# A change to a kernel

A Trainium2 kernel in raw Bass for eight cores. Each change is traced through the code before it is run; then its result is given, and at the end why.

## The inputs

From the reference program:

~~~python
kernel_name = 'mk_vit_tower_d1_tok_img2048_r4_9c4b92'
~~~

The reference program's inputs, by name, type and shape, before any split over the cores:

~~~text
x: float32 [16, 192, 64, 2]
L0_tok_log_dt: float32 [192]
L0_tok_B_ri: float32 [192, 64, 2]
L0_tok_inv_A_real: float32 [192, 64]
L0_tok_A_imag: float32 [192, 64]
L0_attn_qk_w: float32 [512, 512]
L0_attn_vg_w: float32 [1024, 512]
L0_attn_o_w: float32 [512, 512]
L0_attn_a_w: float32 [16, 512]
L0_attn_b_w: float32 [16, 512]
L0_attn_b_bias: float32 [16]
L0_attn_beta_bias: float32 [16]
L0_attn_A_log: float32 [16]
L0_attn_dt_bias: float32 [16]
L0_attn_q_conv_w: float32 [256, 1, 4]
L0_attn_k_conv_w: float32 [256, 1, 4]
L0_attn_v_conv_w: float32 [512, 1, 4]
L0_ffn_gate_up_packed: int32 [2816, 64]
L0_ffn_gate_up_scales: float16 [4, 2816]
L0_ffn_down_packed: int32 [512, 176]
L0_ffn_down_scales: float16 [11, 512]
~~~

## The kernel

This version passes the check below. Parts that the changes do not touch are left out, as marked.

~~~python
import math
from contextlib import ExitStack
import concourse.bass as bass
from concourse import mybir
F32 = mybir.dt.float32
F16 = mybir.dt.float16
F8 = mybir.dt.float8e4
I32 = mybir.dt.int32
ALU = mybir.AluOpType
ACT = mybir.ActivationFunctionType
X = mybir.AxisListType.X
CORES = 8
P = 128
B = 2
T = 192
C = 512
N = 64
H, DK, DV = 16, 16, 32
TC = P // B
NCH = T // TC
SUB = 16
NS = TC // SUB
HH, H8 = 2, 8
U = B * HH
KC = C // P
TAPS = 4
HIST = TAPS - 1
NM = 8
FF = 1408
KF = FF // P
DOWN_FIRST = 6
FG = 2 * FF
NA, NB = 16, 32
HT = T // 2
TP = 16
PC = TC // (2 * TP)
R_POWERS = ((1, 2), (2, 4), (3, 8), (4, 16))
L_POWERS = ((5, 1), (6, 2), (7, 4), (8, 8))
DVE_LEFTS = (1,)
SAMPLES = U * NS
PAIR, COLS = 2 * SUB, 3 * 2 * SUB
# ... lines 42 to 54 left out
UP_PIECES = 4
UPW = FG // UP_PIECES
# ... lines 57 to 71 left out
UP_HALF = UPW // 2
# ... lines 73 to 75 left out
def program(nc, ins, out):
    ctx = ExitStack()
    def sb(name, shape, dt=F32):
        return ctx.enter_context(nc.sbuf_tensor(name, shape, dt))
    def sem(name):
        return ctx.enter_context(nc.semaphore(name))
    def dram(name, shape):
        return nc.dram_tensor(name, shape, F32, kind="Internal").ap()
    with ctx:
        names = {"ident": P, "pairs": 2, "by_head": SPAN, "by_row": 4 * SPAN, "lower": 2 * SUB * SUB, "taps": NM * TAPS, "pair_bias": 3}
        consts = sb("consts", [P, sum(names.values())])
        ident, pairs, by_head, by_row, lower, taps, pair_bias = (
# ... lines 88 to 90 left out
        taps = taps.rearrange("p (m q) -> p m q", q=TAPS)
# ... lines 92 to 94 left out
        wab = sb("wab", [P, KC, 2 * H])
        wgu, wdn = sb("wgu", [P, KC, FG]), sb("wdn", [P, KF, C])
        work = sb("work", [P, KF * P + 4 * P + KC * P])
        hid = work[:, 0:KF * P].rearrange("p (m r) -> p m r", r=P)
        sg = work[:, KF * P:(KF + 4) * P].rearrange("p (k n) -> p k n", k=2)
# ... lines 100 to 107 stand in the diff
        stat = sb("stat", [P, NCH, 2, 16])
        cb, cv = sb("cb", [P, NM, B, HIST + TC]), sb("cv", [P, NM, P])
        ee, yy = sb("ee", [P, C]), sb("yy", [P, C])
        gate = sb("gate", [P, KC, P])
        arena = sb("arena", [P, SAMPLES * COLS + SAMPLES * 2 * PAIR])
# ... lines 113 to 116 left out
        vt, vsb = sb("vt", [P, SAMPLES, DV]), sb("vsb", [P, 2, SAMPLES, DV])
# ... lines 118 to 122 left out
        gp = sb("gp", [P, 2, 2 * SUB])
        dec = sb("dec", [P, SUB, SUB])
        am, tm = sb("am", [P, 17 * SUB]), sb("tm", [P, 17 * SUB])
# ... lines 126 to 129 left out
        state, carry, rr = sb("state", [P, U, DV]), sb("carry", [P, 3, U, DV]), sb("rr", [P, U, DV])
        osb, norms = sb("osb", [P, SAMPLES, DV]), sb("norms", [P, 3, SAMPLES])
        of = x2T
# ... lines 133 to 137 left out
        def cut(q):
            k = q % 2
            if q < UP_PIECES:
                width, nib = UPW, flat[:, 3 * UPW + k * UPW:3 * UPW + (k + 1) * UPW]
# ... lines 142 to 148 stand in the diff
        ps = ctx.enter_context(nc.psum_tensor("ps", [P, 8, 512], F32))
        hd = dram("h_scratch", (NCH, TC, NA, B, NB))
        kkd = dram("kk_scratch", (NCH, SAMPLES, H8 // 2, SUB, 2, PAIR))
        pzd = dram("pz_scratch", (NCH, P, SUB, PZ))
        block = ctx.enter_context(nc.Block())
        def sems(prefix, names):
            return [sem(prefix + n) for n in names.split()]
# ... lines 156 to 164 stand in the diff
        v_sb = sem("v_sb")
        p_z, p_e, p_one, p_ln, p_dif, p_dec, p_mask, p_pz, p_out, p_in = sems("p_", "z e one ln dif dec mask pz out in")
        r_sol, r_key, r_z, r_zp, r_ks, r_r, r_zk, r_s, r_o = sems("r_", "sol key z zp ks r zk s o")
        o_sq, o_on, o_g, o_att, o_res = sems("o_", "sq on g att res")
        f_xn, f_xTp, f_xT, f_gu, f_sg, f_hid, f_y, f_sy, f_res, f_out = sems("f_", "xn xTp xT gu sg hid y sy res out")
# ... lines 170 to 201 left out
        def dve_order(rights, lefts, codes, normalise, take, decays, growth, spans, masks, flip, invert, start, resid, renew, output, gated, attend, hidden, down):
# ... lines 203 to 215 left out
            spans(0)
            masks(0)
            take(0, 1)
            rights(4)
# ... lines 220 to 229 stand in the diff
            resid(0, 2)
            renew(0, 2)
            resid(0, 3)
# ... lines 233 to 301 left out
        def pool_order(lefts, codes):
# ... lines 303 to 309 left out
            lefts(4)
            lefts(5)
            codes(2)
# ... lines 313 to 321 stand in the diff
            fetch(0)
            normalise(0)
# ... lines 324 to 330 stand in the diff
            take(0, 1)
            decays(0)
            growth(0)
            half(2)
            sums(0)
# ... lines 336 to 345 stand in the diff
            start(0, 0)
            start(0, 1)
            half(4)
# ... lines 349 to 355 stand in the diff
            take(1, 1)
            act_qk(1)
            growth(1)
            expand(1)
            opened(1)
# ... lines 361 to 409 left out
            down(1)
            hidden(2, 0)
            hidden(2, 1)
            hidden(2, 2)
            hidden(2, 3)
# ... lines 415 to 430 stand in the diff
            tok(3)
            start(0, 0)
# ... lines 433 to 438 stand in the diff
            ab(1)
            keys(0, 2)
            parts(0, 2)
            keys(0, 3)
            parts(0, 3)
# ... lines 444 to 508 left out
        def counted(order, names):
            before, passed = {}, dict.fromkeys(names, 0)
            def noting(name):
                def piece(*at_):
                    before[(name, *at_)] = dict(passed)
                    passed[name] += 1
                return piece
# ... lines 516 to 523 stand in the diff
            if q < UP_PIECES:
                sides = lambda a: a.rearrange("p (a n) -> p a n", a=2)
                return [(sides(wgu[:, k, :])[:, :, q * UP_HALF:(q + 1) * UP_HALF], sides(value[:, k:4 * UPW:4]), sides(scale)) for k in range(KC)]
            if q == UP_PIECES:
# ... lines 528 to 530 left out
        def decoded_before(engine, q):
            passed = DECODE[:DECODE.index(q) + 1]
            engine.wait_ge(dve_decoded, sum(DVE_TILES[p] for p in passed))
            engine.wait_ge(pool_decoded, sum(POOL_TILES[p] for p in passed))
        def sample(g, b, s):
# ... lines 536 to 541 stand in the diff
            return htok[b * TC:(b + 1) * TC, c, :].rearrange("t (a l) -> t a l", l=NB)
        units = [(g, b) for g in range(HH) for b in range(B)]
        quads = [slice(PAIR * k, PAIR * (k + 1)) for k in range(P // PAIR)]
        def conv_rows(m):
# ... lines 546 to 554 left out
        def _(sp):
# ... lines 556 to 559 left out
            for dst, name in ((wqkv, "wqkv"), (wg, "wg"), (wo, "wo")):
                sp.dma_start(dst[:], ins[name].rearrange("(k p) n -> p k n", p=P)).then_inc(weights_in, 16)
            sp.dma_start(wab[:], ins["wab"].rearrange("(k p) n -> p k n", p=P)).then_inc(weights_in, 16)
            def load_codes(q):
                k = q % 2
                words_, scale, _, _ = cut(q)
                if q in FREED_BY:
                    decoded_before(sp, FREED_BY[q])
                if q < UP_PIECES:
                    cols = slice(q * UPW, (q + 1) * UPW)
                    for half in range(2):
                        sp.dma_start(words_[half * N:(half + 1) * N], ins["gup"][:, cols]).then_inc(code_in[q], 16)
                        for g in range(KC):
                            at_ = half * N + g * 16
                            sp.dma_start(scale[at_:at_ + 16], ins["gus"][g:g + 1, cols].to_broadcast([16, UPW])).then_inc(code_in[q], 16)
                elif q == UP_PIECES:
                    sp.wait_ge(a_h, NCH * PC)
                    sp.dma_start(words_[:, 0:C], ins["dnp"][0:P, :]).then_inc(code_in[q], 16)
                    for g in range(8):
                        sp.dma_start(scale[g * 16:g * 16 + 16, 0:C], ins["dns"][g:g + 1, :].to_broadcast([16, C])).then_inc(code_in[q], 16)
                else:
                    y = q - UP_PIECES - 1
                    rest = ins["dnp"][P + 16 * y:P + 16 * y + 16, :]
                    sp.dma_start(words_[:, 0:C], rest.unsqueeze(1).to_broadcast([16, 8, C])).then_inc(code_in[q], 16)
                    sp.dma_start(scale[:, 0:C], ins["dns"][8 + y:9 + y, :].to_broadcast([P, C])).then_inc(code_in[q], 16)
            def made(c):
                sp.wait_ge(a_hsb, 2 * c + 2)
                for g in range(4 if c else 2):
                    sp.dma_start(hd[c, g::4].rearrange("q a b l -> (a b) q l"), token_rows(g)).then_inc(a_hout, 16)
            def fetch(c):
                sp.wait_ge(a_hout, 16 * 4 * (c + 1))
                for b in range(B if c else 1):
                    sp.dma_start(token_major(c, b), hd[c, :, :, b, :]).then_inc(a_hin, 16)
            def evacuate(c):
                sp.wait_ge(k_sb, HH * (c + 1))
                for k, rows_ in enumerate(quads):
                    dst = kkd[c, :, k].rearrange("n j h x -> j n (h x)")
                    sp.dma_start(dst, kksb[rows_.start:rows_.start + SUB]).then_inc(k_out, 16)
# ... lines 598 to 605 left out
            def samplewise(c):
# ... lines 607 to 609 left out
                src = pzd[c].rearrange("(n h) i x -> (h i) n x", h=H8)
                sp.dma_start(pzh[:, c % 2], src).then_inc(p_in, 16)
            def down(c):
                sp.wait_ge(f_res, c + 1)
                for b in range(B):
                    sp.dma_start(out[b, c * TC:(c + 1) * TC, :], htok[b * TC:(b + 1) * TC, c, :]).then_inc(f_out, 16)
            sp_order(made, fetch, load_codes, evacuate, pairwise, invert, samplewise, down)
            sp.wait_ge(a_hout, 16 * 4 * NCH)
# ... lines 618 to 621 left out
        def _(dve):
            count = [0]
            def go(i):
                count[0] += 1
                i.then_inc(dve_done, 1)
            def settle():
                dve.wait_ge(dve_done, count[0])
# ... lines 629 to 638 stand in the diff
            k, r, bits = expw[0], expw[1], expw[2].bitcast(I32)
            def behind(n):
                dve.wait_ge(dve_done, count[0] - n)
                return dve
            halves_ = slice(0, HT), slice(HT, 2 * HT + 1)
# ... lines 644 to 711 left out
            def squares(k):
                lo, im = power_at(k), imaginary_at(k)
                both = powers[:, lo:im + 1:im - lo, :]
                dve.wait_ge(a_pow, k) if k else None
                go(behind(1).tensor_tensor(sq2, both, both, ALU.mult))
                dve.scalar_tensor_tensor(powers[:, imaginary_at(k + 1), :], powers[:, lo, :], 2.0, powers[:, im, :], ALU.mult, ALU.mult).then_inc(a_pow, 1)
# ... lines 718 to 755 left out
            dve.wait_ge(a_pow, 8)
            settle()
            dve.tensor_tensor(first[:, 0], x1[:, 0], x2[:, 0], ALU.subtract).then_inc(a_first, 1)
            dve.scalar_tensor_tensor(first[:, 1], x1[:, 1], -1.0, x2[:, 1], ALU.mult, ALU.subtract).then_inc(a_first, 1)
            dve.wait_ge(const_in, 16 * N_CONST)
            settle()
            dve.wait_ge(a_first, 2)
            dve.tensor_tensor(pair_bias[:, 1:2], pair_bias[:, 1:2], pair_bias[:, 2:3], ALU.add).then_inc(dve_set, 1)
# ... lines 764 to 770 stand in the diff
                    at_ = power_at(k)
                    full = [P, 2, TP, m]
                    old, new = right[:, :, :, 0:m], right[:, :, :, m:2 * m]
                    cross = ee[:, 0:2 * TP * m].rearrange("p (r t j) -> p r t j", r=2, j=m)
                    go(dve.tensor_tensor(new, old, powers[:, at_, cols].unsqueeze(1).unsqueeze(3).to_broadcast(full), ALU.mult))
                    step(dve.tensor_tensor(cross, right[:, ::-1, :, 0:m], powers[:, at_ + 1:at_ + 3, cols].unsqueeze(3).to_broadcast(full), ALU.mult))
                    last = dve.tensor_tensor(new, new, cross, ALU.add)
# ... lines 778 to 785 stand in the diff
                    full = [P, 2, TP, w]
                    old, new = left[:, :, :, 0:w], left[:, :, :, w:2 * w]
                    cross = ee[:, 0:2 * TP * w].rearrange("p (r t j) -> p r t j", r=2, j=w)
# ... lines 789 to 805 stand in the diff
                    unpacking(src, spare).then_inc(unpacked, 1)
                else:
                    by = shift[:, 0:1] if q < UP_PIECES else shift[:, 1:2]
                    step(dve.tensor_scalar(nib, src, by, HIGH_NIBBLES, ALU.logical_shift_left, ALU.bitwise_and))
                    unpacking(nib, src).then_inc(unpacked, 1)
                dve.wait_ge(unpacked, DECODE.index(q) + 1)
                for tile, value, scale in coded(q)[POOL_TILES[q]:]:
                    dve.tensor_tensor(tile, value, scale, ALU.mult).then_inc(dve_decoded, 1)
# ... lines 814 to 831 left out
            def triangle(a, size):
                each = a.rearrange("p (g x) -> p g x", x=17 * 2 * size)
                at_ = [0, 17 * size, 16 * size]
                return [each[:, :, o:o + 16 * size].rearrange("p g (r q) -> p g r q", q=16)[:, :, :, 0:size] for o in at_]
            def normalise(c):
# ... lines 837 to 853 stand in the diff
            def decays(c):
                dve.wait_ge(b_zin, c + 1)
                dve.wait_ge(p_pz, c)
# ... lines 857 to 859 left out
            def growth(c):
# ... lines 861 to 866 left out
            def spans(c):
# ... lines 868 to 895 left out
            def invert(c):
# ... lines 897 to 903 left out
                turn = xm[:, 0:8].rearrange("p (g i) -> p g i", i=2)
# ... lines 905 to 933 left out
            def resid(c, s):
                n = NS * c + s
                here, by_unit, grown_k, _, decay = unit_parts(c, s)
                dve.wait_ge(p_in, 16 * (c + 1))
                dve.wait_ge(r_ks, n + 1)
                step(dve.tensor_tensor(carry[:, 0], by_unit(ps[:, 7, 0:P]), grown_k, ALU.mult))
                dve.wait_ge(v_sb, c + 1)
                dve.tensor_tensor(rr[:], carry[:, 0], vsb[:, c % 2, here, :], ALU.subtract).then_inc(r_r, 1)
                dve.wait_ge(r_s, n)
                step(dve.tensor_tensor(carry[:, 1], state[:], decay, ALU.mult))
            def renew(c, s):
# ... lines 945 to 947 left out
                dve.tensor_tensor(state[:], carry[:, 1], by_unit(ps[:, 3, 0:P]), ALU.subtract).then_inc(r_s, 1)
                step(dve.tensor_tensor(carry[:, 2], by_unit(ps[:, 3, P:2 * P]), grown_q, ALU.mult))
                dve.wait_ge(o_on, c)
                dve.tensor_tensor(osb[:, here, :], carry[:, 2], by_unit(ps[:, 3, 2 * P:3 * P]), ALU.subtract).then_inc(r_o, 1)
            def output(c):
                total, root, spare = norms[:, 0], norms[:, 1], norms[:, 2]
# ... lines 954 to 959 left out
            def gated(c):
# ... lines 961 to 965 left out
                for g in range(HH):
                    there, opened = (a[:, 2 * g:2 * g + 2, :].rearrange("p h (n i) -> p h n i", i=SUB) for a in (of, gate))
                    i = dve.tensor_tensor(there, by_sample(yy[:])[:, g], opened, ALU.mult)
                i.then_inc(o_g, 1)
            def attend(c):
                dve.wait_ge(o_att, c + 1)
                dve.tensor_tensor(htok[:, c, :], htok[:, c, :], ps[:, OUT_BANK[c], :], ALU.add).then_inc(o_res, 1)
                dve.wait_ge(o_res, c + 1)
                norm(c, 1, htok[:, c, :])
            def hidden(c, j):
# ... lines 976 to 979 left out
                dve.tensor_tensor(hid[:, m:m + w, :].rearrange("p m r -> p (m r)"), sg[:, n % 2, 0:w * P], ps[:, 4 + n % 2, 2 * P:(2 + w) * P], ALU.mult).then_inc(f_hid, 1)
            def down(c):
                st = stat[:, c, 1]
                dve.wait_ge(f_sy, c + 1)
                step(dve.tensor_scalar(st[:, 12:13], st[:, 12:13], 1.0 / C, EPS_Y / FP8_SCALE ** 4, ALU.mult, ALU.add))
                rsqrt(st[:, 13:14], st[:, 12:13], st[:, 14:15], True)
                dve.scalar_tensor_tensor(htok[:, c, :], ps[:, 6, :], st[:, 13:14], htok[:, c, :], ALU.mult, ALU.add).then_inc(f_res, 1)
# ... lines 987 to 993 stand in the diff
                i.then_inc(pool_done, 1)
            def settle():
                pool.wait_ge(pool_done, count[0])
            def step(i):
                go(i)
                settle()
            def lefts(i):
                cols = slice(i * TP, (i + 1) * TP)
# ... lines 1002 to 1008 stand in the diff
                    full = [P, 2, TP, w]
                    old, new = left[:, :, :, 0:w], left[:, :, :, w:2 * w]
                    real = powers[:, at_, cols].unsqueeze(1).unsqueeze(3).to_broadcast(full)
                    sides = powers[:, at_ + 1:at_ + 3, cols].unsqueeze(3).to_broadcast(full)
# ... lines 1013 to 1020 left out
                    step(pool.tensor_tensor(left_t[:], old[:, 0], sides[:, 1], ALU.mult))
                    pool.tensor_tensor(new[:, 1], new[:, 1], left_t[:], ALU.add).then_inc(a_left, 1)
            def codes(q):
# ... lines 1024 to 1029 stand in the diff
        @block.scalar
        def _(act):
            act.dma_start(cc[:, 0:3, :], ins["coef"]).then_inc(set_in, 16)
            act.wait_ge(sin_in, 1)
            act.activation(cc[:, 6:8, :], cc[:, 6:8, :], ACT.Sin).then_inc(sin_out, 1)
            act.wait_ge(a_pow, 4)
            act.activation(powers[:, 3:13:3, :], powers[:, 4:14:3, :], ACT.Copy, scale=-1.0).then_inc(a_neg, 1)
# ... lines 1037 to 1055 stand in the diff
                    act.dma_start(hd[c, g::4].rearrange("q a b l -> (a b) q l"), token_rows(g)).then_inc(a_hout, 16)
            def fetch(c):
                act.wait_ge(a_hout, 16 * 4 * (c + 1))
                act.dma_start(token_major(c, 1), hd[c, :, :, 1, :]).then_inc(a_hin, 16)
            def rows_used(*piece):
                n = before_act[piece]
                act.wait_ge(b_xTp, n["normalise"])
                act.wait_ge(l_sum, n["act_qk"])
                act.wait_ge(f_xTp, n["attend"])
                act.wait_ge(f_sy, n["down"])
            def normalise(c):
                st = stat[:, c, 0]
                act.wait_ge(n_scale, before_dve["normalise", c]["normalise"] + before_dve["normalise", c]["attend"] + 1)
                rows_used("normalise", c)
                act.activation(xn[:], htok[:, c, :], ACT.Identity, scale=st[:, 9:10], bias=st[:, 11:12]).then_inc(b_xn, 1)
            def turn(c):
                act.wait_ge(b_xTp, c + 1)
                act.wait_ge(b_gp, c)
                act.wait_ge(b_qkv, 2 * c)
                act.wait_ge(b_ab, c)
                act.activation(xT[:].rearrange("p k r -> p (k r)"), ps[:, 4, :], ACT.Copy).then_inc(b_xT, 1)
            def taken(c, half):
# ... lines 1078 to 1083 stand in the diff
                    act.activation(there, like(cb[:, m, :, 0:TC]), ACT.Copy, scale=taps[:, m, 0:1]).then_inc(b_tap, 1)
            def take(c, half):
                if half == 0:
                    act.wait_ge(dve_set, 1)
                    act.wait_ge(b_hist, c)
                    act.wait_ge(k_gram, HH * c)
                    act.wait_ge(k_bd, 4 * c)
                else:
                    act.wait_ge(b_vhist, c)
                    act.wait_ge(b_vadd, c)
# ... lines 1094 to 1100 stand in the diff
            def expand(c):
                act.wait_ge(b_silu, c + 1)
                if c >= 2:
                    act.wait_ge(r_zk, NS * (c - 1))
                for which in (1, 0):
                    src = cv[:, 2 * which:2 * which + 2, :].rearrange("p g (n i) -> p g n i", i=SUB)
                    for h in range(2):
                        dst = kq[:, c % 2, :, which, h * SUB:(h + 1) * SUB].rearrange("p (g n) i -> p g n i", g=HH)
                        act.activation(dst, src, ACT.Copy, scale=pairs[:, h:h + 1]).then_inc(k_bd, 1)
            def solve(c):
                act.wait_ge(p_in, 16 * (c + 1))
                act.wait_ge(r_z, HH * c)
                for h in range(2):
                    dst = tpk[:, :, 0:2 * PAIR].rearrange("p n (z x) -> p n z x", z=2)[:, :, :, h * SUB:(h + 1) * SUB]
                    src = pzh[:, c % 2, :, 0:2 * SUB].rearrange("p n (z x) -> p n z x", z=2)
                    act.activation(dst, src, ACT.Copy, scale=pairs[:, h:h + 1]).then_inc(r_sol, 1)
            def sums(c):
                act.wait_ge(l_sum, c + 1)
                act.wait_ge(p_mask, c)
                act.activation(zp[:, 2:4, :], ps[:, 5, 0:2 * SUB].rearrange("p (z i) -> p z i", z=2)[:, ::-1], ACT.Copy).then_inc(l_in, 1)
            def gates(c):
                act.wait_ge(b_ab, c + 1)
                act.wait_ge(p_pz, c)
                act.activation(zsb, ps[0:2 * H, 6, 0:P], ACT.Copy).then_inc(b_zsb, 1)
            def spread(c):
                act.wait_ge(b_zp, c + 1)
                act.wait_ge(p_z, c)
                act.activation(zp[:, 0:2, :], ps[:, 6, P:P + 2 * SUB].rearrange("p (z i) -> p z i", z=2), ACT.Copy).then_inc(b_zin, 1)
            def act_v(c):
                act.wait_ge(b_vadd, c + 1)
                if c >= 2:
                    act.wait_ge(r_r, NS * (c - 1))
                act.activation(vsb[:, c % 2], vt[:], ACT.Silu).then_inc(v_sb, 1)
            def opened(c):
                act.wait_ge(b_gp, c + 1)
                act.wait_ge(o_g, c)
                act.activation(gate[:].rearrange("p m r -> p (m r)"), ps[:, 6, :], ACT.Silu).then_inc(b_gate, 1)
            def decays(c):
                act.wait_ge(p_z, c + 1)
                act.activation(gw[:, 4:6, :], gw[:, 2:4, :], ACT.Exp).then_inc(p_e, 1)
            def growth(c):
                act.wait_ge(p_one, c + 1)
                act.activation(gw[:, 7, :], gw[:, 4, :], ACT.Ln).then_inc(p_ln, 1)
            def spans(c):
# ... lines 1145 to 1147 left out
                act.activation(gw[:, 9, :], gp[:, 0, SUB:], ACT.Exp).then_inc(p_dec, 1)
            def evacuate(c, g):
                act.wait_ge(k_out, 64 * c)
                act.wait_ge(k_gram, HH * c + g + 1)
                dst = kksb[:, g * B * NS:(g + 1) * B * NS, :].rearrange("p n (h q i) -> p n q h i", h=2, q=2)
                src = ps[:, 1 + g, :].rearrange("p (n q h i) -> p n q h i", q=2, h=2, i=SUB)
# ... lines 1154 to 1156 left out
            def start(c, g):
# ... lines 1158 to 1160 left out
                act.activation(zz[:, c % 2, g * B * NS:(g + 1) * B * NS, :].rearrange("p n x -> p (n x)"), ps[:, 1 + g, :], ACT.Copy).then_inc(r_zp, 1)
            def output(c):
# ... lines 1163 to 1165 left out
            def attend(c):
                st = stat[:, c, 1]
                act.wait_ge(n_scale, before_dve["attend", c]["normalise"] + before_dve["attend", c]["attend"] + 1)
                rows_used("attend", c)
                src = htok[:, c, :].rearrange("p (w k s) -> p k s w", k=KC, s=2)
                act.activation(xn[:].rearrange("p (k s w) -> p k s w", k=KC, s=2), src, ACT.Identity, scale=st[:, 9:10], bias=st[:, 11:12]).then_inc(f_xn, 1)
            def rotate(c):
                act.wait_ge(f_xTp, c + 1)
                act.wait_ge(f_gu, len(PAIRS) * c)
                act.activation(x2T[:].rearrange("p k r -> p (k r)"), ps[:, OUT_BANK[c], :], ACT.Copy).then_inc(f_xT, 1)
            def hidden(c, j):
# ... lines 1177 to 1181 left out
                act.activation(sg[:, n % 2, 0:w * P], ps[:, 4 + n % 2, 0:w * P], ACT.Silu, scale=FP8_SCALE).then_inc(f_sg, 1)
            def down(c):
                st = stat[:, c, 1]
# ... lines 1185 to 1191 stand in the diff
            pe.wait_ge(dve_set, 1)
            def emptied_4(*piece):
# ... lines 1194 to 1204 stand in the diff
            def emptied_6(*piece):
                n = before_pe[piece]
                pe.wait_ge(b_zsb, n["ab"])
                pe.wait_ge(b_zin, n["spread"])
                pe.wait_ge(b_gate, n["opened"])
                pe.wait_ge(o_res, min(n["attend"], IN_BANK_6))
                pe.wait_ge(f_xT, min(n["rotate"], IN_BANK_6))
                pe.wait_ge(f_res, n["down"])
            def emptied_for_attend(*piece):
# ... lines 1214 to 1216 left out
                else:
                    n = before_pe[piece]
                    pe.wait_ge(a_hsb, 2 * NCH)
                    pe.wait_ge(o_res, n["attend"])
                    pe.wait_ge(f_xT, n["rotate"])
            def transposed(dst, src, done):
                for k in range(KC):
                    i = pe.transpose(dst[:, k * P:(k + 1) * P], src[:, k * P:(k + 1) * P], ident)
                i.then_inc(done, 1)
            def product(dst, left, right, n=KC):
                for k in range(n):
# ... lines 1228 to 1242 stand in the diff
                emptied_4("normalise", c)
                transposed(ps[:, 4, :], xn[:], b_xTp)
            def project(c, half):
                pe.wait_ge(b_xT, c + 1)
                (emptied_4 if half else emptied_5)("project", c, half)
                if half == 0 and c == 0:
                    pe.wait_ge(weights_in, 16 * 4)
# ... lines 1250 to 1255 stand in the diff
                emptied_6("ab", c)
                product(ps[0:2 * H, 6, 0:P], lambda k: wab[:, k, :], lambda k: xT[:, k, :]).then_inc(b_ab, 1)
            def spread(c):
                pe.wait_ge(b_zsb, c + 1)
                emptied_6("spread", c)
# ... lines 1261 to 1266 left out
            def opened(c):
                emptied_6("opened", c)
                pe.wait_ge(weights_in, 16 * 4)
                pe.wait_ge(b_xT, c + 1)
# ... lines 1271 to 1273 left out
            def sums(c):
                pe.wait_ge(l_sq, c + 1)
                emptied_5("sums", c)
                for s in range(NS):
                    for u, (g, b) in enumerate(units):
                        at_ = g * P + b * TC + s * SUB
                        src = sq[:].rearrange("p (z x) -> p z x", z=2)[:, :, at_:at_ + SUB]
                        i = pe.matmul(ps[32 * u:32 * u + 32, 5, 0:2 * SUB], by_head[:, EARLY - H8 * s:SPAN - H8 * s], src, start=(s == 0), stop=(s == NS - 1))
                i.then_inc(l_sum, 1)
            def gram(c):
                pe.wait_ge(r_zp, HH * c)
                pe.wait_ge(b_silu, c + 1)
                pe.wait_ge(k_bd, 4 * (c + 1))
                for g in range(HH):
                    for b in range(B):
                        for s in range(NS):
                            for rows_ in quads:
                                n, at_ = sample(g, b, s), (b * NS + s) * 2 * PAIR
# ... lines 1292 to 1294 left out
            def start(c, g):
# ... lines 1296 to 1298 left out
                for at_ in range(B * NS):
                    n = g * B * NS + at_
                    for rows_ in quads:
                        i = pe.matmul(ps[rows_, 1 + g, at_ * 2 * PAIR:(at_ + 1) * 2 * PAIR], tpk[rows_, n, 0:PAIR], tpk[rows_, n, PAIR:], start=True, stop=True)
                i.then_inc(r_z, 1)
            def tiles(s):
                return [(u, u * NS + s, rows_) for u in range(U) for rows_ in quads]
            def keys(c, s):
# ... lines 1307 to 1312 stand in the diff
                pe.wait_ge(r_o, n)
                for u, at_, rows_ in tiles(s):
                    pe.matmul(ps[rows_, 3, P + u * DV:P + (u + 1) * DV], kq[rows_, c % 2, at_, 0], state[rows_, u], start=True, stop=True)
            def parts(c, s):
                n = NS * c + s
                pe.wait_ge(r_r, n + 1)
# ... lines 1319 to 1324 left out
            def warm(i):
                pe.wait_ge(r_r, before_pe["warm", i]["keys"])
                for _ in range(WARM):
                    pe.matmul(ps[:, 7, P:2 * P], ident, ident, start=True, stop=True)
            def attend(c):
                pe.wait_ge(o_g, c + 1)
                emptied_for_attend("attend", c)
                product(ps[:, OUT_BANK[c], :], lambda k: of[:, k, :], lambda k: wo[:, k, :]).then_inc(o_att, 1)
            def rotate(c):
# ... lines 1334 to 1336 left out
            def hidden(c, j):
# ... lines 1338 to 1344 left out
                for a, first in enumerate((0, FF)):
                    for e in range(w):
                        at_ = first + (m + e) * P
                        i = product(ps[:, 4 + n % 2, (2 * a + e) * P:(2 * a + e + 1) * P], lambda k: wgu[:, k, at_:at_ + P], lambda k: x2T[:, k, :])
                i.then_inc(f_gu, 1)
            def down_first(c):
# ... lines 1351 to 1354 left out
                for k in range(DOWN_FIRST):
                    pe.matmul(ps[:, 6, :], hid[:, k, :], wdn[:, k, :], start=(k == 0), stop=False)
            def down(c):
                pe.wait_ge(f_hid, len(PAIRS) * (c + 1))
# ... lines 1359 to 1365 stand in the diff
    from concourse.bass_utils import run_bass_kernel_spmd as run
    nc = bacc.Bacc("TRN2", target_bir_lowering=False, num_devices=CORES, dynamic_dma_scratch_size=1024)
    x = np.asarray(inputs["x"])
    g = {k[3:]: np.asarray(v) for k, v in inputs.items() if k.startswith("L0_")}
# ... lines 1370 to 1396 left out
    conv = np.concatenate([g["attn_q_conv_w"], g["attn_k_conv_w"], g["attn_v_conv_w"][lanes]]).reshape(NM, P, TAPS).transpose(1, 0, 2).reshape(P, NM * TAPS)
# ... lines 1398 to 1409 left out
~~~

## The check

Each version is built for the chip and then run in the instruction-level simulator with its race detector on. The run must end, and the outputs must be finite and agree with the reference within bounds. A version can fail by a data race, a semaphore race, a deadlock, NaN or inf, wrong values, a read of memory that it has not written, or a refusal by the build. The simulator fills memory that was never written with NaN and refuses most reads of bytes that still belong to an earlier tile. The race detector takes semaphore waits and drains, with what follows from them, as order. Queue order serves between TensorE's matmuls and transposes, except in the row-tile case below; on another engine it does not order a compute instruction's write after an earlier compute instruction's read, whatever the distance. It also counts as data races, when nothing orders them, two engines on one PSUM bank and 32-partition quadrant, reads included; two matmuls from different row tiles of one tiling mode into one bank and quadrant; and two Pool instructions in which different Q7 cores both read or both write the same 16 partitions, the cores being counted from each operand's start partition. A wait on an engine's compute instruction covers its earlier compute instructions. Most reads of SBUF or PSUM bytes last written under another tensor's name are refused, padding included.

## Change 1, to the kernel above

~~~diff
--- before.py
+++ after.py
@@ -100,8 +100,7 @@
         x2T = work[:, (KF + 4) * P:].rearrange("p (k r) -> p k r", r=P)
         powers = sb("powers", [P, 26, HT])
         first = sb("first", [P, 2, HT, B])
-        right, left = sb("right", [P, 2, TP, NB]), sb("left", [P, 2, TP, NA * B])
-        padded = sb("padded", [P, 2, TP, 2, NB])
+        rights_, lefts_ = sb("right", [P, 2, 2, TP, NB]), sb("left", [P, 2, 2, TP, NA * B])
         left_t = sb("left_t", [P, TP, NA])
         htok, xn, xT = sb("htok", [P, NCH, C]), sb("xn", [P, C]), sb("xT", [P, KC, P])
         hsb, sq = sb("hsb", [P, C]), xn
@@ -142,7 +141,7 @@
                 code_, scale_ = flat[:, k * UPW:(k + 1) * UPW], flat[:, 2 * UPW + k * UPW // 2:2 * UPW + (k + 1) * UPW // 2]
             else:
                 width = C
-                own = padded[:].rearrange("p r t h l -> p (r t h l)") if q == UP_PIECES else work
+                own = rights_[:].rearrange("p k r t l -> p (k r t l)") if q == UP_PIECES else work
                 code_, scale_ = own[:, k * C:(k + 1) * C], own[:, 2 * C + k * C // 2:2 * C + (k + 1) * C // 2]
                 nib = own[:, 3 * C:4 * C]
             return code_.bitcast(I32), scale_.bitcast(F16), nib.bitcast(I32), width
@@ -156,9 +155,9 @@
         const_in, weights_in, exp_in, set_in, x_in, dve_set, sin_in, sin_out = sems("", "const_in weights_in exp_in set_in x_in dve_set sin_in sin_out")
         code_in = [sem("code_in%d" % q) for q in range(len(TILES))]
         unpacked, dve_decoded, pool_decoded = (sem(n) for n in ("unpacked", "dve_decoded", "pool_decoded"))
-        a_pow, a_neg, a_first, a_zero, a_right, a_left, a_pad, a_h, a_hsb, a_hout, a_hin = sems("a_", "pow neg first zero right left pad h hsb hout hin")
+        a_pow, a_neg, a_first, a_right, a_left, a_turn, a_h, a_hsb, a_hout, a_hin = sems("a_", "pow neg first right left turn h hsb hout hin")
         n_scale = sem("n_scale")
-        b_xn, b_xTp, b_xT, b_qkv, b_cb, b_tap, b_conv, b_silu, b_hist, b_vadd, b_vhist = sems("b_", "xn xTp xT qkv cb tap conv silu hist vadd vhist")
+        b_xn, b_xTp, b_xT, b_qkv, b_cb, b_tap, b_conv, b_silu, b_hist, b_vadd, b_vhist, b_diag, b_mixed = sems("b_", "xn xTp xT qkv cb tap conv silu hist vadd vhist diag mixed")
         b_ab, b_zsb, b_zp, b_zin, b_gp, b_gate = sems("b_", "ab zsb zp zin gp gate")
         l_sq, l_sum, l_in = sems("l_", "sq sum in")
         k_bd, k_gram, k_sb, k_out, k_in, k_t = sems("k_", "bd gram sb out in t")
@@ -220,10 +219,10 @@
             invert(0)
             codes(6)
             codes(2)
-            resid(0, 0)
             start(0)
             normalise(1)
             rights(5)
+            resid(0, 0)
             renew(0, 0)
             resid(0, 1)
             renew(0, 1)
@@ -313,9 +312,9 @@
             codes(7)
             codes(3)
             codes(4)
-        def act_order(pad, half, made, fetch, normalise, turn, take, act_qk, expand, solve, sums, gates, spread, act_v, opened, decays, growth, spans, evacuate, start, output, attend, rotate, hidden, down):
-            pad(0)
-            pad(1)
+        def act_order(diagonals, half, made, fetch, normalise, turn, take, act_qk, expand, solve, sums, gates, spread, act_v, opened, decays, growth, spans, evacuate, start, output, attend, rotate, hidden, down):
+            diagonals(0)
+            diagonals(1)
             half(0)
             half(1)
             made(0)
@@ -324,7 +323,6 @@
             turn(0)
             take(0, 0)
             gates(0)
-            pad(2)
             spread(0)
             act_qk(0)
             expand(0)
@@ -336,10 +334,8 @@
             evacuate(0, 0)
             spans(0)
             evacuate(0, 1)
-            pad(3)
             act_v(0)
             half(3)
-            pad(4)
             opened(0)
             solve(0)
             normalise(1)
@@ -349,7 +345,6 @@
             turn(1)
             gates(1)
             output(0)
-            pad(5)
             spread(1)
             take(1, 0)
             decays(1)
@@ -415,16 +410,17 @@
             hidden(2, 4)
             hidden(2, 5)
             down(2)
-        def pe_order(tok, normalise, project, ab, spread, opened, sums, gram, start, keys, parts, attend, rotate, hidden, down_first, down, warm):
+        def pe_order(tok, normalise, project, conv, ab, spread, opened, sums, gram, start, keys, parts, attend, rotate, hidden, down_first, down, warm):
             tok(0)
             tok(1)
             normalise(0)
             project(0, 0)
+            conv(0)
             ab(0)
             spread(0)
             project(0, 1)
+            conv(1)
             tok(2)
-            keys(0, 0)
             sums(0)
             opened(0)
             gram(0)
@@ -433,6 +429,7 @@
             start(0, 1)
             tok(4)
             normalise(1)
+            keys(0, 0)
             parts(0, 0)
             keys(0, 1)
             parts(0, 1)
@@ -516,8 +513,8 @@
             order(*(noting(name) for name in names))
             return before
         before_dve = counted(dve_order, ("rights", "lefts", "codes", "normalise", "take", "decays", "growth", "spans", "masks", "flip", "invert", "start", "resid", "renew", "output", "gated", "attend", "hidden", "down"))
-        before_act = counted(act_order, ("pad", "half", "made", "fetch", "normalise", "turn", "take", "act_qk", "expand", "solve", "sums", "gates", "spread", "act_v", "opened", "decays", "growth", "spans", "evacuate", "start", "output", "attend", "rotate", "hidden", "down"))
-        before_pe = counted(pe_order, ("tok", "normalise", "project", "ab", "spread", "opened", "sums", "gram", "start", "keys", "parts", "attend", "rotate", "hidden", "down_first", "down", "warm"))
+        before_act = counted(act_order, ("diagonals", "half", "made", "fetch", "normalise", "turn", "take", "act_qk", "expand", "solve", "sums", "gates", "spread", "act_v", "opened", "decays", "growth", "spans", "evacuate", "start", "output", "attend", "rotate", "hidden", "down"))
+        before_pe = counted(pe_order, ("tok", "normalise", "project", "conv", "ab", "spread", "opened", "sums", "gram", "start", "keys", "parts", "attend", "rotate", "hidden", "down_first", "down", "warm"))
         def coded(q):
             value = cut(q)[2].bitcast(F8)
             scale = cut(q)[1]
@@ -536,6 +533,14 @@
             return (g * B + b) * NS + s
         def by_sample(a):
             return a.rearrange("p (g n h i) -> p g h n i", g=HH, h=2, i=SUB)
+        def diagonal(m, q):
+            at_ = q // 2 * FF + (3 - m // 4) * UP_HALF + q % 2 * P
+            return wgu[:, m % 4, at_:at_ + P]
+        def diagonals_read(engine, q):
+            if q == 3:
+                engine.wait_ge(b_conv, 1)
+            if q == 2:
+                engine.wait_ge(b_mixed, 1)
         def token_rows(g):
             return hsb[32 * g:32 * g + NA * B, :].rearrange("p (q l) -> p q l", l=NB)
         def token_major(c, b):
@@ -629,10 +634,10 @@
             def step(i):
                 go(i)
                 settle()
-            for a in (cb[:, :, :, 0:HIST], state[:], gp[:], tm[:], ps[:, 1:3, :], right[:, 1, :, 0]):
+            for a in (cb[:, :, :, 0:HIST], state[:], gp[:], tm[:], ps[:, 1:3, :], rights_[:, :, 1, :, 0]):
                 go(dve.memset(a, 0.0))
             settle()
-            go(dve.memset(right[:, 0, :, 0], 1.0))
+            go(dve.memset(rights_[:, :, 0, :, 0], 1.0))
             step(dve.memset(tm[:, 0:256:17], 1.0))
             dve.wait_ge(exp_in, 16)
             ai, br, bi, ar, t1, t2, s_, c_, em, er, ei, t3, fr, fi = (cc[:, i, :] for i in range(14))
@@ -764,7 +769,9 @@
             dve.wait_ge(dve_set, 1)
             def rights(i):
                 cols = slice(i * TP, (i + 1) * TP)
-                dve.wait_ge(a_pad, 2 * i)
+                right = rights_[:, i % 2]
+                if i >= 2:
+                    dve.wait_ge(a_h, i - 1)
                 dve.wait_ge(a_neg, 1)
                 step(dve.tensor_copy(right[:, :, :, 1], powers[:, 0:2, cols]))
                 for k, m in R_POWERS:
@@ -778,8 +785,10 @@
                     last.then_inc(a_right, 1) if k == 4 else step(last)
             def lefts(i):
                 cols = slice(i * TP, (i + 1) * TP)
+                left = lefts_[:, i % 2]
                 dve.wait_ge(a_neg, 2)
-                dve.wait_ge(a_h, i)
+                if i >= 2:
+                    dve.wait_ge(a_h, i - 1)
                 step(dve.tensor_copy(left[:, :, :, 0:B], first[:, :, cols, :]))
                 for k, m in L_POWERS:
                     at_, w = power_at(k), m * B
@@ -789,17 +798,18 @@
                     go(dve.tensor_tensor(new, old, powers[:, at_, cols].unsqueeze(1).unsqueeze(3).to_broadcast(full), ALU.mult))
                     step(dve.tensor_tensor(cross, left[:, ::-1, :, 0:w], powers[:, at_ + 1:at_ + 3, cols].unsqueeze(3).to_broadcast(full), ALU.mult))
                     last = dve.tensor_tensor(new, new, cross, ALU.add)
-                    last.then_inc(a_left, 1) if k == 8 else step(last)
+                    last.then_inc(a_turn, 1) if k == 8 else step(last)
             def codes(q):
                 src, _, nib, _ = cut(q)
                 dve.wait_ge(code_in[q], 16 * CODE_LOADS[q])
                 if q in UNPACK_AFTER:
                     decoded_before(dve, UNPACK_AFTER[q])
+                diagonals_read(dve, q)
                 def unpacking(part, spare):
                     step(dve.tensor_scalar(spare, part, MAGNITUDES, 2, ALU.bitwise_and, ALU.logical_shift_right))
                     return dve.scalar_tensor_tensor(part, part, SIGNS, spare, ALU.bitwise_and, ALU.bitwise_or)
                 if q == UP_PIECES:
-                    spare = padded[:].rearrange("p r t h l -> p (r t h l)")[:, C:2 * C].bitcast(I32)
+                    spare = rights_[:].rearrange("p k r t l -> p (k r t l)")[:, C:2 * C].bitcast(I32)
                     step(dve.tensor_scalar(nib, src, 4, HIGH_NIBBLES, ALU.logical_shift_left, ALU.bitwise_and))
                     step(dve.tensor_scalar(src, src, HIGH_NIBBLES, None, ALU.bitwise_and))
                     step(unpacking(nib, spare))
@@ -837,17 +847,21 @@
                 dve.wait_ge(a_hin, 16 * B * (c + 1))
                 norm(c, 0, htok[:, c, :])
             def take(c, half):
-                dve.wait_ge(b_tap, NM * c + 4 * half + 4)
+                if c:
+                    dve.wait_ge(b_tap, NM * (c - 1) + 4 * half + 4)
                 ms = range(4 * half, 4 * half + 4)
-                for q in range(1, TAPS):
+                for q in range(1, TAPS if c else 0):
                     for m in ms:
                         there, like = conv_rows(m)
                         i = dve.scalar_tensor_tensor(there, like(cb[:, m, :, q:q + TC]), taps[:, m, q:q + 1], there, ALU.mult, ALU.add)
                         i.then_inc(b_conv, 1) if half == 0 and (q, m) == (TAPS - 1, ms[-1]) else go(i)
                     settle()
                 if half:
+                    if c == 0:
+                        dve.wait_ge(b_mixed, 1)
                     dve.wait_ge(v_sb, c)
-                    dve.transpose(vt[:].rearrange("p n v -> p (n v)"), cv[:, 4:8, :].rearrange("p m r -> p (m r)")).then_inc(b_vadd, 1)
+                    mixed = cv[:, 4:8, :].rearrange("p m r -> p (m r)") if c else ps[:, 4, :]
+                    dve.transpose(vt[:].rearrange("p n v -> p (n v)"), mixed).then_inc(b_vadd, 1)
                 dve.wait_ge(b_vadd if half else b_conv, c + 1)
                 dve.tensor_copy(cb[:, ms[0]:ms[-1] + 1, :, 0:HIST], cb[:, ms[0]:ms[-1] + 1, :, TC:TC + HIST]).then_inc(b_vhist if half else b_hist, 1)
             full = [P, SUB, SUB]
@@ -987,7 +1001,6 @@
             dve_order(rights, lefts, codes, normalise, take, decays, growth, spans, masks, flip, invert, start, resid, renew, output, gated, attend, hidden, down)
         @block.gpsimd
         def _(pool):
-            pool.memset(padded[:], 0.0).then_inc(a_zero, 1)
             count = [0]
             def go(i):
                 count[0] += 1
@@ -1002,7 +1015,9 @@
                 pool.wait_ge(a_first, 2)
                 pool.wait_ge(a_neg, 2)
                 pool.wait_ge(a_pow, 8)
-                pool.wait_ge(a_h, i)
+                left = lefts_[:, i % 2]
+                if i >= 2:
+                    pool.wait_ge(a_h, i - 1)
                 step(pool.tensor_copy(left[:, :, :, 0:B], first[:, :, cols, :]))
                 for k, m in L_POWERS:
                     at_, w = power_at(k), m * B
@@ -1024,6 +1039,7 @@
                 pool.wait_ge(unpacked, DECODE.index(q) + 1)
                 if q == UP_PIECES:
                     decoded_before(pool, UNPACK_AFTER[q])
+                diagonals_read(pool, q)
                 for tile, value, scale in coded(q)[:POOL_TILES[q]]:
                     pool.tensor_tensor(tile, value, scale, ALU.mult).then_inc(pool_decoded, 1)
             pool_order(lefts, codes)
@@ -1037,19 +1053,17 @@
             act.wait_ge(a_pow, 8)
             act.activation(powers[:, 16:26:3, :], powers[:, 15:25:3, :], ACT.Copy, scale=-1.0).then_inc(a_neg, 1)
             act.wait_ge(const_in, 16 * N_CONST)
-            act.wait_ge(a_zero, 1)
-            def pad(i):
-                act.wait_ge(a_right, i + 1)
-                act.wait_ge(a_h, i)
-                for h in range(2):
-                    part = slice(h * N, (h + 1) * N)
-                    act.activation(padded[part, :, :, h, :], right[part], ACT.Copy).then_inc(a_pad, 1)
+            def diagonals(half):
+                for m in range(4 * half, 4 * half + 4):
+                    for q in range(TAPS):
+                        act.activation(diagonal(m, q), ident, ACT.Copy, scale=taps[:, m, q:q + 1]).then_inc(b_diag, 1)
             def half(i):
                 act.wait_ge(a_h, i + 1)
                 act.wait_ge(a_hout, 16 * 4 * (i // PC))
-                part = slice(i % PC * 128, (i % PC + 1) * 128)
-                src, dst = (a.rearrange("p (h x) -> p h x", h=2)[:, :, part] for a in (ps[:, 0, :], hsb[:]))
-                act.activation(dst, src, ACT.Copy).then_inc(a_hsb, 1)
+                part = slice(i % PC * P, (i % PC + 1) * P)
+                for h in range(2):
+                    move = act.activation(hsb[:, 2 * P * h:2 * P * (h + 1)][:, part], ps[:, 7 * h, 2 * P:][:, part], ACT.Copy)
+                move.then_inc(a_hsb, 1)
             def made(c):
                 act.wait_ge(a_hsb, 2 * c + 2)
                 for g in range(2, 4):
@@ -1078,6 +1092,8 @@
                 ms = slice(4 * half, 4 * half + 4)
                 act.wait_ge(b_qkv, 2 * c + half + 1)
                 act.activation(cb[:, ms, :, HIST:], ps[:, 5 - half, :].rearrange("p (m b t) -> p m b t", m=4, b=B), ACT.Copy).then_inc(b_cb, 1)
+                if c == 0:
+                    return
                 act.wait_ge(b_cb, 2 * c + half + 1)
                 for m in range(4 * half, 4 * half + 4):
                     there, like = conv_rows(m)
@@ -1094,7 +1110,8 @@
                 taken(c, half)
             def act_qk(c):
                 act.wait_ge(b_conv, c + 1)
-                act.activation(cv[:, 0:4, :], cv[:, 0:4, :], ACT.Silu).then_inc(b_silu, 1)
+                mixed = cv[:, 0:4, :].rearrange("p m r -> p (m r)")
+                act.activation(mixed, mixed if c else ps[:, 5, :], ACT.Silu).then_inc(b_silu, 1)
                 act.wait_ge(b_silu, c + 1)
                 rows_used("act_qk", c)
                 act.activation(sq[:], cv[:, 0:4, :].rearrange("p m r -> p (m r)"), ACT.Square).then_inc(l_sq, 1)
@@ -1185,7 +1202,7 @@
                 act.wait_ge(f_y, c + 1)
                 rows_used("down", c)
                 act.activation(xn[:], ps[:, 6, :], ACT.Square, accum_out=st[:, 12:13]).then_inc(f_sy, 1)
-            act_order(pad, half, made, fetch, normalise, turn, take, act_qk, expand, solve, sums, gates, spread, act_v, opened, decays, growth, spans, evacuate, start, output, attend, rotate, hidden, down)
+            act_order(diagonals, half, made, fetch, normalise, turn, take, act_qk, expand, solve, sums, gates, spread, act_v, opened, decays, growth, spans, evacuate, start, output, attend, rotate, hidden, down)
         @block.tensor
         def _(pe):
             pe.wait_ge(const_in, 16 * N_CONST)
@@ -1194,11 +1211,13 @@
                 n = before_pe[piece]
                 pe.wait_ge(b_xT, n["normalise"])
                 pe.wait_ge(b_cb, n["project"] // 2 * 2)
+                pe.wait_ge(b_vadd, n["conv"] // 2)
                 if n["hidden"]:
                     pe.wait_ge(f_hid, (n["hidden"] + 1) // 2 * 2 - 1)
             def emptied_5(*piece):
                 n = before_pe[piece]
                 pe.wait_ge(l_in, n["sums"])
+                pe.wait_ge(b_silu, min(n["conv"], 1))
                 if n["project"]:
                     pe.wait_ge(b_cb, (n["project"] + 1) // 2 * 2 - 1)
                 pe.wait_ge(f_hid, n["hidden"] // 2 * 2)
@@ -1228,15 +1247,21 @@
                     i = pe.matmul(dst, left(k), right(k), start=(k == 0), stop=(k == n - 1))
                 return i
             def tok(i):
-                pe.wait_ge(a_zero, 1)
+                pe.wait_ge(a_right, i + 1)
                 pe.wait_ge(a_hsb, i)
-                pe.wait_ge(a_pad, 2 * i + 2)
-                pe.wait_ge(a_left, i + 1)
+                if before_pe["tok", i]["keys"]:
+                    pe.wait_ge(r_r, before_pe["tok", i]["keys"])
+                if i in DVE_LEFTS:
+                    pe.wait_ge(a_turn, 1 + DVE_LEFTS.index(i))
+                else:
+                    pe.wait_ge(a_left, i + 1 - sum(k < i for k in DVE_LEFTS))
                 for t in range(TP):
                     g, q = t % 4, i % PC * (TP // 4) + t // 4
-                    dst = ps[32 * g:32 * g + 32, 0, :].rearrange("p (h x) -> p h x", h=2)[:, :, q * NB:(q + 1) * NB]
-                    pe.matmul(dst, left[:, 0, t, :], padded[:, 0, t, :, :], start=True, stop=False)
-                    x = pe.matmul(dst, left[:, 1, t, :], padded[:, 1, t, :, :], start=False, stop=True)
+                    for r in range(2):
+                        for h in range(2):
+                            part = slice(h * N, (h + 1) * N)
+                            dst = ps[32 * g:32 * g + 32, 7 * h, 2 * P + q * NB:2 * P + (q + 1) * NB]
+                            x = pe.matmul(dst, lefts_[part, i % 2, r, t, :], rights_[part, i % 2, r, t, :], start=(r == 0), stop=(r == 1))
                 x.then_inc(a_h, 1)
             def normalise(c):
                 pe.wait_ge(b_xn, c + 1)
@@ -1250,6 +1275,18 @@
                 for m in range(4 * half, 4 * half + 4):
                     i = product(ps[:, 5 - half, (m % 4) * P:(m % 4 + 1) * P], lambda k: wqkv[:, k, m * P:(m + 1) * P], lambda k: xT[:, k, :])
                 i.then_inc(b_qkv, 1)
+            def conv(half):
+                pe.wait_ge(b_cb, half + 1)
+                pe.wait_ge(b_diag, 4 * TAPS * (half + 1))
+                (emptied_4 if half else emptied_5)("conv", half)
+                for m in range(4 * half, 4 * half + 4):
+                    if half:
+                        dst = by_sample(ps[:, 4, :])[:, m // 2 % 2, m % 2].rearrange("p (b s) i -> p b s i", b=B)
+                    else:
+                        dst = ps[:, 5, m * P:(m + 1) * P].rearrange("p (b s i) -> p b s i", b=B, i=SUB)
+                    for q in range(TAPS):
+                        i = pe.matmul(dst, diagonal(m, q), cb[:, m, :, q:q + TC].rearrange("p b (s i) -> p b s i", i=SUB), start=(q == 0), stop=(q == TAPS - 1))
+                i.then_inc(b_mixed if half else b_conv, 1)
             def ab(c):
                 pe.wait_ge(b_xT, c + 1)
                 pe.wait_ge(weights_in, 16 * 4)
@@ -1307,6 +1344,7 @@
                 n = NS * c + s
                 pe.wait_ge(k_bd, 4 * (c + 1))
                 pe.wait_ge(r_s, n)
+                pe.wait_ge(a_hsb, before_pe["keys", c, s]["tok"])
                 for u, at_, rows_ in tiles(s):
                     i = pe.matmul(ps[rows_, 7, u * DV:(u + 1) * DV], kq[rows_, c % 2, at_, 1], state[rows_, u], start=True, stop=True)
                 i.then_inc(r_ks, 1)
@@ -1359,7 +1397,7 @@
                 for k in range(DOWN_FIRST, KF):
                     i = pe.matmul(ps[:, 6, :], hid[:, k, :], wdn[:, k, :], start=False, stop=(k == KF - 1))
                 i.then_inc(f_y, 1)
-            pe_order(tok, normalise, project, ab, spread, opened, sums, gram, start, keys, parts, attend, rotate, hidden, down_first, down, warm)
+            pe_order(tok, normalise, project, conv, ab, spread, opened, sums, gram, start, keys, parts, attend, rotate, hidden, down_first, down, warm)
 def kernel(**inputs):
     import numpy as np
     import concourse.bacc as bacc
~~~

### Trace

**Step 1. Hunks in order.**
- SBUF: `right`, `left`, `padded` become `rights_` and `lefts_`, two slots each.
- `cut(4)` stages in `rights_`.
- Semaphores: `a_zero`, `a_pad` go; `a_turn`, `b_diag`, `b_mixed` come.
- `dve_order`: `resid(0, 0)` follows `rights(5)`.
- `act_order`: `pad` goes, two `diagonals` come.
- `pe_order`: `conv(0)`, `conv(1)` come; `keys(0, 0)` follows `tok(4)`, `normalise(1)`.
- `diagonal` places 128-column blocks in `wgu`; `diagonals_read` guards decodes 2 and 3.
- DVE: memsets, `rights`, `lefts`, `codes`, `take` change.
- Pool: memset gone, `lefts` slot, guard in `codes`.
- ACT: `half` reads banks 0 and 7; `taken` returns early for c=0; `act_qk(0)` reads bank 5.
- PE: `emptied_4/5`, `tok`, `conv`, `keys` waits.

**Step 2. Space.** Per partition, floats before: 1024 + 1024 + 2048. After: 2·2·16·32 = 2048 twice. The total is equal at 4096. `own` needs 4·512 = 2048, which is exactly `rights_`. One more semaphore is net.

**Step 3. Slots of `rights_`.** The memsets write column 0 of both slots: zeros in r=1, ones in r=0. `rights(0)` and `rights(1)` write columns 1..31 with no `a_h` wait. `rights(2)` waits `a_h` ≥ 1, which is `tok(0)`, slot 0's reader. `rights(5)` waits 4, which is `tok(3)`, slot 1. The deleted `a_pad` wait also ordered the reuse of `ee`. Does `rights(1)` overwrite `cross` while the last add of `rights(0)` reads it? The first instruction is `step(dve.tensor_copy(...))`, whose wait covers the earlier add. `lefts` opens with a `step` too. The piece-4 load waits `a_h` ≥ 6, so all six readers are done.

**Step 4. Slots of `lefts_`.** Pool makes 0, 2, 3, 4, 5 and DVE makes 1. `tok(0)` waits `a_left` ≥ 1, `tok(1)` waits `a_turn` ≥ 1, `tok(2)` waits `a_left` ≥ 2, `tok(5)` waits 5. These match the increments per engine, so no threshold mixes two engines. Pool's `lefts(3)` rewrites DVE's slot 1 after `a_h` ≥ 2, and `tok(1)` waited for `a_turn`.

**Step 5. `tok` arithmetic.** Half h contracts partitions 64h..64h+63 with M=32, N=32, and lands in bank 7h, columns 256+32q. For i=0, q runs 0..3; for i=1, 4..7. `half(i)` copies columns 256+128(i%2), 128 wide, to `hsb` at 256h + the same offset, the former layout. Both row tiles would collide if they shared a bank; h=0 goes to bank 0 and h=1 to bank 7. Flags: per destination r=0 starts and r=1 accumulates, and no other start falls in that bank and quadrant between, since the other half has another bank.

**Step 6. Bank 7 sharing.** `keys` writes columns 0..127, DVE `resid` reads them, ACT `half` reads columns 256 on. `keys(0, 0)` has five `tok` before it and waits `a_hsb` ≥ 5, hence after `half(4)`. A later `tok(5)` waits `r_r` ≥ the count of keys, so DVE's read has ended. `resid` reads only after `r_ks`, itself after the `a_hsb` wait, so ACT and DVE do not meet. `warm` waits only `r_r`; its calls, if there are any, and the place of `tok(5)`, are left out. A `warm` directly behind `tok(5)` would be exposed, but nothing printed shows one.

**Step 7. Does the order still progress?** `keys(0, 0)` needs `half(4)`, which follows ACT `opened(0)`, `solve(0)`, `normalise(1)`, `start(0, 0)`, `start(0, 1)`. `solve(0)` needs the DVE inversion, before `resid`. `normalise(1)` needs DVE `normalise(1)`, now before `resid(0, 0)`. ACT `start` needs `r_z`, from PE starts ahead of `tok(4)`. `tok(4)` needs `a_right` 5 (`rights(4)`, before `invert(0)`) and `half(3)`. `rights(5)` needs `a_h` 4, from `tok(3)`. No cycle. For chunk 1, keys after `tok(5)` need `half(5)`, whose place in ACT is left out.

**Step 8. Diagonals' place.** UP_HALF = 352. For m<4, at_ is 1056 or 1184, plus 1408 for q≥2; the last column is 1311, within piece 3's 1056..1407. For m≥4 it is 704..959, within piece 2. k = m%4, so 32 blocks are distinct. Piece 3's decode waits `b_conv` ≥ 1 and piece 2's waits `b_mixed` ≥ 1, on both engines. PE took `b_diag` 16 and 32 first, so ACT's writes are ordered too. ACT waited `const_in` before reading `ident` and `taps`. DVE's shown `codes(2)` follows `take(0, 1)`, and Pool's follows `lefts(5)`; neither blocks `conv`. Pool's wait at 1 on `b_conv` is covered by PE's increment, since DVE's comes at chunk 1, after DVE's own wait for `b_conv` ≥ 1 in `take(0, 0)`.

**Step 9. `conv(0)`.** It waits `b_cb` ≥ 1, so ACT's read of bank 5 has ended. `cb` history zeros came under `dve_set`. Each m accumulates four taps over 128 columns: start clears the bank's bits, but the earlier groups are finished, so their data stays. The diagonal as stationary operand gives taps·x per row, the former FIR. ACT Silu reads bank 5 after `b_conv`; `sums(0)` then waits `b_silu` ≥ min(2,1) = 1. `cv[0:4]` is written by Silu before Square and `expand` read it.

**Step 10. `conv(1)`.** It waits `b_cb` ≥ 2. The destination has n=8 split as b=2, s=4, stride 32, matching the moving operand 2×4×16. m=4..7 give (g,h) = (0,0),(0,1),(1,0),(1,1), filling all 512 columns. `conv_rows` is left out, so agreement with the former v layout rests on `by_sample`, which has g n h i order and 32-wide blocks. DVE transposes bank 4 into `vt` after `b_mixed`; one PSUM input is legal. PE's `normalise(1)` waits `b_vadd` ≥ 2//2 = 1.

**Step 11. Counts in `take`.** ACT adds to `b_tap` for c≥1 only. DVE waits 4 and 8 at c=1, 12 and 16 at c=2; these match. The history copies wait `b_conv` 1 or `b_vadd` 1, both after PE read `cb`. `b_conv` reaches 2 by DVE at c=1, as `act_qk(1)` needs.

**Step 12. Weighing.** No printed line yields a fault. The riskiest new access is the bank 7 sharing of `tok` with keys and `resid`, closed by `pe.wait_ge(a_hsb, before_pe["keys", c, s]["tok"])` and the `r_r` wait in `tok`. What remains is unseen: the places of `half(5)`, `tok(5)` and any `warm`. The forecast is a pass.

Verdict before the run: it passes the check (chance of passing: 77 in 100).

### Result

The version passed the check.

## Why change 1 passed

A near version failed with a data race:

~~~text
PsumBankConflict: PSUM bank conflict (core 0): PE WRITE(ps) and the earlier PE WRITE(ps) both use PSUM bank 0, partitions 0-31, and nothing orders them: the earlier instruction is PE instruction #1 and engine PE is only synchronized with PE instructions through #0. PSUM collision: two Tensor Engine matmuls from different row tiles (stationary operands at SBUF partitions 0 and 64, tiling mode 64x32) write the same PSUM bank quadrant (partitions 0-31 and 0-31) without ordering. The PE array runs different row tiles of one tiling mode concurrently; on trn2 this is NRT error 1004 (PSUM_COLLISION) at 4 or more fp32 columns per matmul and silently wrong sums at 1-2 columns.
[cut]
~~~

From that version to this one (the hunks that bear on the fault; 2 others are left out):

~~~diff
--- before.py
+++ after.py
@@ -220,8 +220,8 @@
             codes(6)
             codes(2)
-            resid(0, 0)
             start(0)
             normalise(1)
             rights(5)
+            resid(0, 0)
             renew(0, 0)
             resid(0, 1)
@@ -422,5 +422,4 @@
             conv(1)
             tok(2)
-            keys(0, 0)
             sums(0)
             opened(0)
@@ -431,4 +430,5 @@
             tok(4)
             normalise(1)
+            keys(0, 0)
             parts(0, 0)
             keys(0, 1)
@@ -1061,7 +1061,8 @@
                 act.wait_ge(a_h, i + 1)
                 act.wait_ge(a_hout, 16 * 4 * (i // PC))
-                part = slice(i % PC * 128, (i % PC + 1) * 128)
-                src, dst = (a.rearrange("p (h x) -> p h x", h=2)[:, :, part] for a in (ps[:, 0, :], hsb[:]))
-                act.activation(dst, src, ACT.Copy).then_inc(a_hsb, 1)
+                part = slice(i % PC * P, (i % PC + 1) * P)
+                for h in range(2):
+                    move = act.activation(hsb[:, 2 * P * h:2 * P * (h + 1)][:, part], ps[:, 7 * h, 2 * P:][:, part], ACT.Copy)
+                move.then_inc(a_hsb, 1)
             def made(c):
                 act.wait_ge(a_hsb, 2 * c + 2)
@@ -1248,7 +1249,11 @@
             def tok(i):
                 pe.wait_ge(a_right, i + 1)
-                if i >= 2:
-                    pe.wait_ge(a_hsb, i - 1)
-                pe.wait_ge(a_left, i + 1)
+                pe.wait_ge(a_hsb, i)
+                if before_pe["tok", i]["keys"]:
+                    pe.wait_ge(r_r, before_pe["tok", i]["keys"])
+                if i in DVE_LEFTS:
+                    pe.wait_ge(a_turn, 1 + DVE_LEFTS.index(i))
+                else:
+                    pe.wait_ge(a_left, i + 1 - sum(k < i for k in DVE_LEFTS))
                 for t in range(TP):
                     g, q = t % 4, i % PC * (TP // 4) + t // 4
@@ -1256,5 +1261,5 @@
                         for h in range(2):
                             part = slice(h * N, (h + 1) * N)
-                            dst = ps[32 * g:32 * g + 32, 0, (h * 8 + q) * NB:(h * 8 + q + 1) * NB]
+                            dst = ps[32 * g:32 * g + 32, 7 * h, 2 * P + q * NB:2 * P + (q + 1) * NB]
                             x = pe.matmul(dst, lefts_[part, i % 2, r, t, :], rights_[part, i % 2, r, t, :], start=(r == 0), stop=(r == 1))
                 x.then_inc(a_h, 1)
@@ -1340,4 +1345,5 @@
                 pe.wait_ge(k_bd, 4 * (c + 1))
                 pe.wait_ge(r_s, n)
+                pe.wait_ge(a_hsb, before_pe["keys", c, s]["tok"])
                 for u, at_, rows_ in tiles(s):
                     i = pe.matmul(ps[rows_, 7, u * DV:(u + 1) * DV], kq[rows_, c % 2, at_, 1], state[rows_, u], start=True, stop=True)
~~~

The riskiest place is `tok`. One K=128 product against the zero-filled `padded` became two 64-row products per term, from stationary operands at partitions 0 and 64. The two run as different row tiles, and queue order does not serialize those. `dst = ps[32 * g:32 * g + 32, 7 * h, ...]` gives each half its own bank, 0 or 7.

The near version wrote both halves into bank 0. Its message names PE instruction #1 as the earlier write, with PE synchronized only through #0. It gives stationary operands at partitions 0 and 64, tiling mode 64x32 and output partitions 0-31, which fits an h=0 and an h=1 matmul at the start of `tok(0)`. The deciding rule is that different row tiles of one tiling mode may not write one bank and quadrant unordered. The message and the PSUM page both state it, the page with measured error 1004.

Using bank 7 makes `tok` share it with `keys`, `resid` and `half`. Among what orders that sharing are `pe.wait_ge(a_hsb, i)`, the `r_r` wait in `tok`, the `a_hsb` wait in `keys`, and `move.then_inc(a_hsb, 1)` in `half`, which covers both copies. Moving `keys(0, 0)` behind `tok(4)` would stall a `resid(0, 0)` placed before `start(0)`, so that call moved behind `rights(5)`. Whether the near version, with only its bank changed, would deadlock or race again was not run.

The trace in hindsight. Step 5 decided it: it asked whether the two row tiles meet in one bank and closed that with bank 7h. Steps 6 and 7 then closed the new sharing of bank 7 and the order of `keys(0, 0)`. Step 4 (Pool making pieces 0, 2 and 3), step 6 (`warm`, `tok(5)`), step 7 (`half(5)`), step 8 (where the remaining decodes stand) and step 10 (`conv_rows`) rested on left-out lines. The pass settles those doubts for the simulator: no unordered `warm`, no stall at `half(5)`, and a v layout that agrees with the reference. It settles nothing for the chip.

To carry over. When one full-height matmul is split into partition halves, check that products from different row tiles of one tiling mode go to different PSUM banks or quadrants, or are ordered by a wait or an explicit drain, then recheck every other user of the newly shared bank and the issue order its waits require.
